# A change to a kernel

A Trainium2 kernel in raw Bass. Each change is traced through the code before it is run; then its result is given, and at the end why.

## The inputs

The reference program's inputs, by name, type and shape:

~~~text
x: float32 [1250, 768]
src: int32 [21250]
dst: int32 [21250]
edge_weight1: float32 [21250, 1]
L0_gnn_W_ah: float32 [768, 768]
L0_gnn_b_ah: float32 [768]
L0_gnn_W0: float32 [768, 768]
L0_gnn_a_src0: float32 [4, 192]
L0_gnn_a_dst0: float32 [4, 192]
L0_gnn_b0: float32 [768]
L0_gnn_W1: float32 [768, 768]
L0_gnn_a_src1: float32 [4, 192]
L0_gnn_a_dst1: float32 [4, 192]
L0_gnn_b1: float32 [768]
L0_gnn_W2: float32 [768, 768]
L0_gnn_a_src2: float32 [4, 192]
L0_gnn_a_dst2: float32 [4, 192]
L0_gnn_b2: float32 [768]
L0_gnn_W_out: float32 [2304, 768]
L0_gnn_b_out: float32 [768]
L0_mix_w_qkv: float32 [2304, 768]
L0_mix_w_proj: float32 [768, 768]
L0_mix_b_proj: float32 [768]
L0_mix_proj_mat: float32 [256, 64]
L0_ffn_switch_w: float32 [768, 8]
L0_ffn_switch_b: float32 [8]
L0_ffn_w1: float32 [8, 768, 384]
L0_ffn_b1: float32 [8, 384]
L0_ffn_w2: float32 [8, 384, 768]
L0_ffn_b2: float32 [8, 768]
~~~

## The kernel

This version passes the check below. Parts that the changes do not touch are left out, as marked.

~~~python
import itertools
from contextlib import ExitStack
import concourse.bass as bass
from concourse import mybir
ALU = mybir.AluOpType
ACT = mybir.ActivationFunctionType
AX = mybir.AxisListType
F32 = mybir.dt.float32
BF16 = mybir.dt.bfloat16
I32 = mybir.dt.int32
U32 = mybir.dt.uint32
U16 = mybir.dt.uint16
N, D, E = 1250, 768, 21250
P = 128
NT = -(-N // P)
KD = D // 128
LAYERS, GH, GC = 3, 4, 192
LH = LAYERS * GH
# ... lines 19 to 21 left out
HEADS, HD, FEATS = 12, 64, 256
PAIRS = HEADS // 2
# ... lines 24 to 42 left out
TURN = 32
# ... lines 44 to 51 left out
HALF = NT // 2
HN = HALF * P
SPLITS = NT // 2
ITEMS = 2 * SPLITS
HROWS = D // 2
WEIGHT_SETS = 5
# ... lines 58 to 64 stand in the diff
def tiles_of_slots(e):
    return -(-(e + 1) * CAP // SP)
def at(t):
# ... lines 68 to 73 left out
def in_step(stages, n):
    for i in range(n + max(lag for lag, _ in stages)):
# ... lines 76 to 79 left out
def paced(*tracks):
    live = [[iter(steps), rate, 0.0] for steps, rate in tracks]
    while live:
        for track in list(live):
            track[2] += track[1]
            while track[2] >= 1:
                track[2] -= 1
                for step in track[0]:
                    if step is None:
                        break
                    yield step
                else:
                    live.remove(track)
                    break
        yield None
# ... lines 95 to 143 left out
def projection_steps():
# ... lines 145 to 171 left out
    yield from k_tops(PAIRS - 1)
# ... lines 173 to 179 left out
def graph_steps(done):
    for _ in range(COUNT_DELAY):
        yield None
# ... lines 183 to 190 stand in the diff
            yield "ab_in", lh + 1
        for t in range(NT):
            yield "edge_max", NT * lh + t
# ... lines 194 to 207 stand in the diff
            yield "head_in", i // ITEMS + 1
        yield "edge_z", i
        yield "edge_exp", i
    def finish(i):
        if i % SPLITS == SPLITS - 1:
            yield "finish", i // SPLITS
    yield from in_step([(3, finish), (0, edge_exp), (1, lambda i: [("weigh", i)]), (2, lambda i: [("gather", i)])],
                       LH * ITEMS)
    yield "expert_setup", 0
def mix_order():
    return [(pair, kind, b) for pair in range(PAIRS)
# ... lines 219 to 234 stand in the diff
            for name, k in names:
                if kind == k:
                    yield name, pair, b
        return stage
# ... lines 239 to 254 stand in the diff
            yield "row_mm", 2 * u + half
# ... lines 256 to 261 stand in the diff
def weight_step(block, i):
    if 0 <= i - 2 < KD:
        yield "out_split", KD * block + i - 2
    if 0 <= i < KD:
        yield "out_load", KD * block + i
def node_layer(l):
    u0 = NT * (l + 1)
    def load(t):
        yield "row_in", u0 + t
        yield from weight_step(l + 2, t)
# ... lines 272 to 276 left out
def last_order():
# ... lines 278 to 280 left out
    def loads(t):
        yield "row_in", u0 + t
        if t in (2, 5, 8):
            yield "w1_in", t // 3
            yield "w2_in", t // 3
            yield "b2_in", t // 3
    def new_x(t):
        yield "row_mm", 2 * (u0 + t) + 1
        yield "new_x", t
        yield "new_norm", t
    def choose(t):
        yield "logits", t
        yield "route", t
# ... lines 294 to 307 stand in the diff
            while turned < tiles_of_slots(e):
                yield "slots_turn", turned
                if turned + 4 < ST:
# ... lines 311 to 313 left out
            if e + WEIGHT_SETS < EXPERTS:
                yield "w1_in", e + WEIGHT_SETS
# ... lines 316 to 323 left out
def whole_order():
    yield from first_order()
    done = set()
# ... lines 327 to 332 left out
    def wait_ge(self, name, value):
        if self.passed.get(name, 0) < value:
            self.engine.wait_ge(self.signals[name], TAKEN_OVER[name][1] + value if name in TAKEN_OVER else value)
            self.passed[name] = value
# ... lines 337 to 339 left out
h_mm h_hi asd_in h_out0 h_out1 h_out2 as_turned as_row as_rows_out as_low_in feats_zero feats_in feats_hi feats_lo
v_set v_mm v_copy v_out0 v_out1 qk_mm qk_square qk_hi qk_lo norm_mm diag_in qk_out0 qk_out1 top_mm k_max top_v top_pe
tab_in0 tab_in1 counted count_copied count_turned absent_in ab_in0 ab_in1 edge_max shift_v shift_turned
shift_out node_bias node_out0 node_out1 slot_zeroed mix_bias_in x_biased b1_in bo_in switch_in w1_in0
# ... lines 344 to 348 left out
""".split()
TAKEN_OVER = {
    "shift_in0": ("x_in0", 80), "shift_in1": ("x_in1", 80),
    "bg_in0": ("a_in0", 64), "bg_in1": ("bias_col_in", 16), "v_in0": ("tab_in0", 160),
    "v_in1": ("tab_in1", 160), "q_in0": ("v_out0", 80), "q_in1": ("v_out1", 80), "att_out0": ("qk_out0", 96),
    "att_out1": ("qk_out1", 96), "out_in0": ("ab_in0", 96), "out_in1": ("ab_in1", 96), "row_in0": ("w_in0", 224),
    "row_in1": ("w_in1", 224), "x_again0": ("a_in1", 32), "x_again1": ("w_in2", 224), "mixed_out0": ("h_out0", 160),
    "mixed_out1": ("h_out1", 160),
    "dash_mm": ("x1_mm", 18), "out_mm": ("h_mm", 60), "row_turned": ("turned", 20), "row_mm": ("v_mm", 20),
    "gather_mm": ("qk_mm", 36), "acc_done": ("norm_mm", 36), "feat_used": ("top_mm", 60),
    "f_turned": ("count_turned", 20), "logit_mm": ("as_turned", 10), "hid_mm": ("asd_in", 30),
    "mix_exp": ("x1_relu", 18), "edge_exp": ("h_hi", 30), "acc_copied": ("qk_hi", 36), "att_scaled": ("x1_hi", 18),
    "out_hi": ("w_hi", 42), "row_hi": ("turned_hi", 20), "context_in": ("count_copied", 10), "edge_w": ("x1_lo", 18),
    "q_max": ("turned_lo", 20), "q_feat": ("qk_lo", 36), "out_lo": ("w_lo", 42),
    "row_lo": ("xn_ready", 10), "node_inv": ("wa_sum", 36), "att_inv": ("k_max", 60), "row_sum": ("edge_max", 120),
}
def program(nc, x, src_rows, dst_rows, src_cols, dst_cols, W_ah, b_ah, Wg, a_src, a_dst, bg, W_out, b_out,
            wT_qkv, wT_proj, b_proj, projT, switch_w, switch_b, w1, b1_cols, w2, b2, out):
    ctx = ExitStack()
    with ctx:
        T, V, A, G = nc.tensor, nc.vector, nc.scalar, nc.gpsimd
        sem = {name: ctx.enter_context(nc.semaphore(name)) for name in SIGNALS}
        sem.update({name: sem[first] for name, (first, _) in TAKEN_OVER.items()})
        bank = [ctx.enter_context(nc.psum_tensor(f"bank{i}", [128, 512], F32)) for i in range(8)]
# ... lines 373 to 375 left out
        h_rows = dram("h_rows", (LAYERS, N, GH, HW))
        as_rows = dram("as_rows", (8 * LAYERS, N))
# ... lines 378 to 386 left out
        cursor = [base]
# ... lines 388 to 392 left out
        def put(name, shape, dt=F32):
            t = nc.alloc_sbuf_tensor_at(name, shape, dt, offset=cursor[0])
            cursor[0] += size(shape, dt)
            return t
# ... lines 397 to 407 left out
        cursor[0] = over
# ... lines 409 to 416 left out
        cursor[0] = over
# ... lines 418 to 428 left out
        assert cursor[0] <= after_count
        r_a = cursor[0] = after_count
        xs = put("xs", [P, NT, D])
        r_b = cursor[0]
        cursor[0] = r_a
        x1T = [put(f"x1T_{p}", [128, KD, N], BF16) for p in ("hi", "lo")]
        assert cursor[0] <= r_b
        cursor[0] = r_a
        absent = put("absent", [P, NT, N], BF16)
# ... lines 438 to 453 stand in the diff
        assert cursor[0] <= r_b
        cursor[0] = r_b
        wacc = put("wacc", [P, NT, D])
        x2 = wacc
# ... lines 458 to 463 stand in the diff
        qT = [put(f"qT{i}", [128, 2, N], BF16) for i in range(2)]
        vs = [put(f"vs{i}", [P, NT, 2, HD + 1]) for i in range(2)]
        assert cursor[0] <= r_c
        cursor[0] = r_c
        wg = [[put(f"wg{i}_{p}", [128, KD, WIDE], BF16) for p in ("hi", "lo")] for i in range(2)]
        r_d = cursor[0]
        cursor[0] = r_c
        wv = [put(f"wv_{p}", [128, KD, D], BF16) for p in ("hi", "lo")]
        tab = [[put(f"tab{i}{j}", [P, N], U16) for j in range(TABLES)] for i in range(2)]
        count16 = [put(f"count16_{i}", [P, N], BF16) for i in range(2)]
        assert cursor[0] <= r_d
        cursor[0] = r_c
# ... lines 476 to 480 left out
        cursor[0] = r_c
# ... lines 482 to 484 left out
        cursor[0] = r_c
# ... lines 486 to 488 left out
        cursor[0] = r_d
# ... lines 490 to 497 left out
        after = cursor[0]
        cursor[0] = r5
        wq = [[put(f"wq{i}_{p}", [128, KD, 128], BF16) for p in ("hi", "lo")] for i in range(2)]
        sq = [put(f"sq{i}", [128, 4 * P]) for i in range(3)]
        v_out = [put(f"v_row{i}", [P, PAIRS, 2, HD + 1]) for i in range(2)]
        qk_out = [put(f"qk_row{i}", [128, 2, N], BF16) for i in range(2)]
        kmax, top = put("kmax", [P, PAIRS * NT]), put("top", [128, 4])
        pf = put("pf", [128, 2 * FEATS])
        r_e = max(after, cursor[0])
        cursor[0] = r_d
# ... lines 508 to 514 stand in the diff
        qf = [put(f"qf{i}", [128, 2 * MT, P]) for i in range(4)]
        context = put("context", [128, MT, 2, HD + 1])
        q_max, q_shift = put("q_max", [P, NT, 2]), put("q_shift", [P, NT, 2])
        inv = put("inv", [P, 2, 2])
        assert cursor[0] <= after_features
        cursor[0] = after_features
        hb1 = put("hb1", [P, NT, HW])
        rb1 = [put(f"shift_b1{j}", [P, N]) for j in range(2)]
        assert cursor[0] <= r_e
        cursor[0] = r_e
        h_out = [put(f"h_row{i}", [P, GH, HW]) for i in range(3)]
        r_f = cursor[0]
        cursor[0] = r_e
        hb = [put("hb0", [P, NT, HW]), hb1]
        bgh = [put(f"bgh{i}", [P, GC]) for i in range(2)]
        assert cursor[0] <= r_f
        cursor[0] = after_features
        w1s.append(put("w1_1", [128, KD, F]))
        w2s.append(put("w2_1", [128, KF, D]))
        r_turned = cursor[0]
        fT = [put(f"fT{i}", [128, KD, P]) for i in range(2)]
        b2r += [put(f"b2r{i}", [128, D]) for i in (1, 2)]
# ... lines 537 to 542 stand in the diff
        r_g = cursor[0]
        ab = [put(f"ab{i}", [P, N]) for i in range(2)]
        rb = [[put(f"shift_b0{j}", [P, N]) for j in range(2)], rb1]
        after = cursor[0]
        assert cursor[0] <= 229368
# ... lines 548 to 563 stand in the diff
        w1s += [put("w1_2", [128, KD, F]), w1_3, w1_4]
        w2s += [put("w2_2", [128, KF, D]), w2_3, w2_4]
        assert cursor[0] <= after
        cursor[0] = r_spent
        hT = [put(f"hT{i}", [128, KF, CAP]) for i in range(2)]
        assert cursor[0] <= over
        cursor[0] = r_d
        got = [put(f"got{i}", [P, D]) for i in range(6)] + sr
        assert cursor[0] <= after_features
# ... lines 573 to 601 left out
        def out_from(jj):
            block, k = divmod(jj, KD)
# ... lines 604 to 619 left out
        def row_bank(i):
            return 5 + (i % 3 if i < 2 * NT * LAYERS else i % 2)
# ... lines 622 to 624 left out
        def tensor_program(engine):
            pe = Waits(engine, sem)
            def three(out_ap, lhs, rhs, first, last, skip=False):
                T.matmul(out_ap, lhs[0], rhs[0], start=first, stop=False, skip_group_check=skip)
                T.matmul(out_ap, lhs[0], rhs[1], start=False, stop=False, skip_group_check=skip)
                return T.matmul(out_ap, lhs[1], rhs[0], start=False, stop=last, skip_group_check=skip)
# ... lines 631 to 639 left out
            def turn(t):
                R = rows(t)
                pe.wait_ge("pool_set", 2)
                pe.wait_ge("xn_ready", t + 1)
                for g in range(2):
                    i = 2 * t + g
                    pe.wait_ge("turned_lo", i - 1)
                    for k in range(3):
                        kk = 3 * g + k
# ... lines 649 to 682 left out
            def as_rows_(_):
                for t in range(NT):
                    R = rows(t)
                    pe.wait_ge("asd_in", NT * LAYERS)
# ... lines 687 to 689 left out
            def v(i):
                t, half = divmod(i, 2)
                R = rows(t)
                pe.wait_ge("asd_in", NT * LAYERS)
# ... lines 694 to 726 left out
            def k_top(i):
# ... lines 728 to 730 left out
                pe.wait_ge("k_max", i - 1)
                dash_into(4 + i % 2, qk_out[0], t).then_inc(sem["top_mm"], 1)
            def top_(_):
                pe.wait_ge("top_v", 1)
                T.transpose(bank[4][0:1, 0:P], top[0:P, 0:1], identP).then_inc(sem["top_pe"], 1)
# ... lines 736 to 770 left out
            def dash(pair, kind, b):
                parts = (kT if kind == "k" else qT)[pair % 2]
                pe.wait_ge(f"{kind}_in{pair % 2}", 16 * (pair // 2 + 1))
# ... lines 774 to 805 left out
            def q_out(pair, b):
# ... lines 807 to 809 left out
                for u in range(2):
# ... lines 811 to 814 left out
                    for hh in range(2):
                        for m in range(MT):
                            ins = T.matmul(ov[0:R, u, hh, :], qf[q % 4][:, hh * MT + m, 0:R], context[:, m, hh, :],
                                           start=u == 0 and hh == 0 and m == 0, stop=m == MT - 1,
                                           skip_group_check=True)
                    ins.then_inc(sem["out_mm"], 1)
            def row_turn(u):
                t = u % NT
                R = rows(t)
                pe.wait_ge("att_scaled", SPLITS * PAIRS)
                pe.wait_ge(f"row_in{u % 2}", 16 * (u // 2 + 1))
                for g in range(2):
                    i = 2 * u + g
# ... lines 828 to 834 stand in the diff
                u, half = divmod(i, 2)
                block, t = divmod(u, NT)
                R = rows(t)
                cs = slice(half * HROWS, (half + 1) * HROWS)
                pe.wait_ge("row_lo", 2 * u + 2)
                pe.wait_ge("row_sum", i - 2 if block < LAYERS else i - 1)
# ... lines 841 to 847 stand in the diff
                R = rows(t)
                pe.wait_ge("acc_copied", 3 * 2 * LH)
                pe.wait_ge("xf_ready", t + 1)
                for g in range(2):
                    pe.wait_ge("f_hi", 2 * t + g - 1)
                    for k in range(3):
                        kk = 3 * g + k
                        ins = T.transpose(bank[g][:, k * P:k * P + R], xf[0:R, t, kk * 128:(kk + 1) * 128], ident_of(t))
# ... lines 856 to 872 left out
            def beat_(t):
                R = rows(t)
                pe.wait_ge("ranks", 1 + RANK_STEPS * t + 2)
                pe.wait_ge("row_sum", 2 * NT * LAYERS)
# ... lines 877 to 882 left out
            def slots_turn(t):
                pe.wait_ge("row_sum", 2 * NT * (LAYERS + 1))
                pe.wait_ge(f"slots_in{t % 4}", 16 * (t // 4 + 1))
                for g in range(2):
                    pe.wait_ge("slots_lo" if g else "slots_hi", t)
                    for k in range(3):
                        kk = 3 * g + k
# ... lines 890 to 892 left out
            def hidden(e):
                pe.wait_ge("slots_hi", tiles_of_slots(e))
                pe.wait_ge("slots_lo", tiles_of_slots(e))
                pe.wait_ge(f"w1_in{e % WEIGHT_SETS}", 16 * (e // WEIGHT_SETS + 1))
# ... lines 897 to 903 left out
            def expert_out(e):
                pe.wait_ge("gelu", KF * (e + 1))
                pe.wait_ge(f"w2_in{e % WEIGHT_SETS}", 16 * (e // WEIGHT_SETS + 1))
# ... lines 907 to 921 left out
        def vector_program(engine):
# ... lines 923 to 929 left out
            def keys(_):
                ve.wait_ge("edge_cols_in", 32)
                V.scalar_tensor_tensor(key_c[:, :], cols[0][:, :], float(N), cols[1][:, :], ALU.mult,
                                       ALU.add).then_inc(sem["keys"], 1)
                ve.wait_ge("pool_set", 5)
                V.tensor_copy(spare[:, :], spare_i[:, :]).then_inc(sem["keys"], 1)
            def ln_stats(b):
# ... lines 937 to 950 left out
                V.tensor_scalar(v, v, LN_EPS, None, ALU.add).then_inc(sem["ln_stat"], 1)
# ... lines 952 to 958 left out
                V.tensor_scalar(u, u, -0.5, 1.5, ALU.mult, ALU.add).then_inc(sem["ln_stat"], 1)
                ve.wait_ge("ln_stat", n + 5)
                V.tensor_tensor(r, r, u, ALU.mult).then_inc(sem["ln_stat"], 1)
            def norm(t):
# ... lines 963 to 965 left out
                V.tensor_scalar(xn[t % 2][0:R, :], xs[0:R, t, :], stats[0:R, t, 12:13], stats[0:R, t, 14:15],
                                ALU.subtract, ALU.mult).then_inc(sem["xn_ready"], 1)
            def turn(t):
                R = rows(t)
                for g in range(2):
                    i = 2 * t + g
                    ks = slice(3 * g, 3 * g + 3)
# ... lines 973 to 980 left out
            def h_set(_):
                for b in h_out:
                    V.memset(b[:, :, :], 0.0).then_inc(sem["h_set"], 1)
                for i, b in enumerate(h_out):
                    ve.wait_ge("h_set", i + 1)
                    V.memset(b[:, :, GC:GC + 1], 1.0).then_inc(sem["h_set"], 1)
# ... lines 987 to 1001 left out
                    ins.then_inc(sem["wa_sum"], 1)
# ... lines 1003 to 1048 left out
            def feats_in(_):
# ... lines 1050 to 1078 left out
                V.tensor_reduce(kmax[0:R, i:i + 1], bank[4 + i % 2][0:R, :], AX.X, ALU.max).then_inc(sem["k_max"], 1)
            def top_(_):
# ... lines 1081 to 1087 left out
                ve.wait_ge("diag_in", 2 * PAIRS * NC)
                V.tensor_scalar(k_shift[:, :, :], diag[:, 1, :, :], top[0:P, 2:3], -1.0, ALU.add,
                                ALU.mult).then_inc(sem["top_v"], 1)
            def count_(t):
# ... lines 1092 to 1094 left out
                V.tensor_tensor(count[:, t, :], tb[0][:, :], tb[1][:, :], ALU.add).then_inc(sem["counted"], 1)
                ve.wait_ge("counted", 2 * t + 1)
                V.tensor_tensor(count[0:R, t, at(t)], count[0:R, t, at(t)], ident_of(t),
                                ALU.add).then_inc(sem["counted"], 1)
# ... lines 1099 to 1109 left out
            def edge_max(i):
# ... lines 1111 to 1114 left out
                ve.wait_ge("edge_max", i)
                V.tensor_tensor_reduce(out=junk[0:R, :], in0=ab[lh % 2][0:R, :], in1=absent[0:R, t, :],
                                       scale=1.0, scalar=-BIG, op0=ALU.add, op1=ALU.max,
                                       accum_out=m_col[0:R, lh, t:t + 1]).then_inc(sem["edge_max"], 1)
            def shifts(l):
                ls = slice(GH * l, GH * (l + 1))
                ad = asd[:, :, 8 * l + 4:8 * l + 8]
                ve.wait_ge("asd_in", NT * LAYERS)
                ve.wait_ge("edge_max", NT * GH * (l + 1))
                ve.wait_ge("shift_v", 4 * l)
                V.tensor_tensor(mz[:, :, :], m_col[:, ls, :].rearrange("p h t -> p t h"), ad,
                                ALU.add).then_inc(sem["shift_v"], 1)
# ... lines 1127 to 1135 left out
                ve.wait_ge("shift_out", 16 * (P // TURN) * l)
                V.transpose(shift_t[:, :, :].rearrange("p t h -> p (t h)"),
                            shift[:, :, :].rearrange("p t h -> p (t h)")).then_inc(sem["shift_turned"], 1)
            def edge_z(i):
# ... lines 1140 to 1143 left out
                ve.wait_ge("as_low_in", LAYERS)
# ... lines 1145 to 1159 left out
            def finish(H):
# ... lines 1161 to 1166 left out
                ins.then_inc(sem["node_inv"], 1)
                ve.wait_ge("node_inv", 2 * H + 1)
                for ws, R in groups:
                    ins = V.reciprocal(rinv[0:R, half, ws], rinv[0:R, half, ws])
                ins.then_inc(sem["node_inv"], 1)
# ... lines 1172 to 1187 left out
            def q_feat(pair, b):
                for u in range(2):
# ... lines 1190 to 1193 left out
                    ve.wait_ge("out_mm", q - 3)
                    V.tensor_scalar(qf[q % 4][:, :, 0:R],
                                    bank[5 + q % 2][:, 0:2 * MT * P].rearrange("p (n c) -> p n c", c=P)[:, :, 0:R], EPS,
                                    None, ALU.add).then_inc(sem["q_feat"], 1)
            def divide(pair, b):
                s = SPLITS * pair + b
                ov = bank[7][0:P, 0:4 * (HD + 1)].rearrange("p (u h d) -> p u h d", u=2, h=2)
                ve.wait_ge("out_mm", NT * pair + 2 * b + 2)
# ... lines 1202 to 1205 left out
                ins.then_inc(sem["att_inv"], 1)
            def out_split(jj):
                ve.wait_ge("out_hi", jj + 1)
                V.tensor_tensor(w_o[jj // KD % 2][1][:, jj % KD, :], st2[jj % 2][:, :],
                                w_o[jj // KD % 2][0][:, jj % KD, :], ALU.subtract).then_inc(sem["out_lo"], 1)
            def x_bias(u):
# ... lines 1212 to 1214 left out
                V.tensor_tensor(xr[u % 2][0:R, :], xr[u % 2][0:R, :], bp[0:R, :], ALU.add).then_inc(sem["x_biased"], 1)
            def row_turn(u):
                R = rows(u % NT)
                for g in range(2):
# ... lines 1219 to 1225 stand in the diff
                    else:
                        V.scalar_tensor_tensor(lo, ps, 0.0, hi, ALU.max, ALU.subtract).then_inc(sem["row_lo"], 1)
            def row_mm(i):
                u, half = divmod(i, 2)
                block, t = divmod(u, NT)
                R = rows(t)
                cs = slice(half * HROWS, (half + 1) * HROWS)
                b = bank[row_bank(i)][0:R, 0:HROWS]
                ve.wait_ge("row_mm", i + 1)
                if block == 0:
# ... lines 1236 to 1241 stand in the diff
                    ve.wait_ge("row_sum", i - 2 * NT + 1)
                    V.tensor_tensor(wacc[0:R, t, cs], b, wacc[0:R, t, cs], ALU.add).then_inc(sem["row_sum"], 1)
            def expert_setup(_):
# ... lines 1245 to 1249 left out
            def new_x(t):
# ... lines 1251 to 1253 left out
                ve.wait_ge("row_sum", 2 * (NT * LAYERS + t + 1))
                ve.wait_ge(f"mixed_in{t % 2}", 16 * (t // 2 + 1))
                V.scalar_tensor_tensor(xt, wacc[0:R, t, :], 0.0, mi[t % 2][0:R, :], ALU.max,
                                       ALU.add).then_inc(sem["x2"], 1)
# ... lines 1258 to 1262 left out
            def new_norm(t):
# ... lines 1264 to 1267 left out
                V.tensor_scalar(v, v, LN_EPS, None, ALU.add).then_inc(sem["x2_norm"], 1)
# ... lines 1269 to 1275 left out
                V.tensor_scalar(u, u, -0.5, 1.5, ALU.mult, ALU.add).then_inc(sem["x2_norm"], 1)
# ... lines 1277 to 1281 left out
            def logits(t):
# ... lines 1283 to 1285 left out
                V.tensor_tensor(lg[0:R, t, :], bank[2][0:R, 0:EXPERTS], sbias[0:R, :],
                                ALU.add).then_inc(sem["route_v"], 1)
            def route(t):
# ... lines 1289 to 1301 left out
                V.tensor_reduce(total, et, AX.X, ALU.add).then_inc(sem["route_v"], 1)
                ve.wait_ge("route_v", n + 6)
                V.reciprocal(prob, total).then_inc(sem["route_v"], 1)
            def rank(t):
                R = rows(t)
                n = 1 + RANK_STEPS * t
                lo, hi = t * P, t * P + R
                prob, which = pm[0:R, 1, t:t + 1], pm[0:R, 2, t:t + 1]
                if t == 0:
                    ve.wait_ge("row_mm", 2 * NT * LAYERS)
                    V.memset(signs[:, 0:1], 1.0)
                    V.memset(signs[:, 1:2], -1.0)
                    V.memset(cnt[:, :, :], 0.0).then_inc(sem["ranks"], 1)
# ... lines 1315 to 1317 left out
                V.tensor_scalar(mate[0:R, 0:hi], ro[0:R, 0:hi], which, None, ALU.is_equal).then_inc(sem["ranks"], 1)
# ... lines 1319 to 1328 left out
                V.scalar_tensor_tensor(win[0:R, 0:R], even[0:R, 0:R], 1.0, earlier[0:R, 0:R], ALU.mult, ALU.mult,
                                       accum_out=cnt[0:R, 2, t:t + 1]).then_inc(sem["ranks"], 1)
            def ranked(_):
                ve.wait_ge("ranks", RANK_STEPS * NT + 1)
                V.tensor_reduce(pm[:, 3, :], cnt[:, :, :].rearrange("p a t -> p t a"), AX.X,
                                ALU.add).then_inc(sem["slotted"], 1)
                ve.wait_ge("beat", NT - 1)
                ve.wait_ge("slotted", 1)
                V.tensor_tensor(pm[:, 3, 0:NT - 1], pm[:, 3, 0:NT - 1], bank[7][:, 0:NT - 1],
                                ALU.add).then_inc(sem["slotted"], 1)
                ve.wait_ge("slotted", 2)
                V.tensor_scalar(pm[:, 4, :], pm[:, 3, :], float(CAP), None, ALU.is_lt).then_inc(sem["slotted"], 1)
                V.scalar_tensor_tensor(pm[:, 5, :], pm[:, 2, :], float(EXPERTS * CAP), pm[:, 3, :], ALU.mult,
                                       ALU.add).then_inc(sem["slotted"], 1)
# ... lines 1343 to 1347 left out
                V.tensor_tensor(slot[:, 0, :], pm[:, 6, :], idx[:, :], ALU.add).then_inc(sem["slotted"], 1)
# ... lines 1349 to 1353 left out
            def dispatch(t):
                R = rows(t)
                ve.wait_ge("slotted", 10)
                V.scalar_tensor_tensor(x2[0:R, t, :], xf[0:R, t, :], pm[0:R, 6, t:t + 1], x2[0:R, t, :], ALU.mult,
                                       ALU.add).then_inc(sem["own"], 1)
# ... lines 1359 to 1363 left out
            def expert_out(e):
                ve.wait_ge(f"b2_in{e % 3}", 16 * (e // 3 + 1))
                for part, (r0, r1) in enumerate(PARTS):
# ... lines 1367 to 1369 left out
                    for half, cs in halves_of(D):
                        i = 4 * e + 2 * part + half
                        ve.wait_ge("out2_mm", i + 1)
                        V.tensor_tensor(orow[o][0:n, cs], bank[4 + i % 4][0:n, 0:HROWS], b2r[e % 3][0:n, cs],
                                        ALU.add).then_inc(sem["expert_row"], 1)
# ... lines 1375 to 1392 left out
        def scalar_program(engine):
# ... lines 1394 to 1409 left out
            def w_split(j):
                buf, parts = w_views(j)
                se.wait_ge(f"w_in{j % 3}", 16 * (j // 3 + 1))
                if 24 <= j < 30:
                    se.wait_ge("h_mm", 2 * NT * (LAYERS - 1))
# ... lines 1415 to 1418 left out
                A.activation(parts[0], buf, ACT.Copy).then_inc(sem["w_hi"], 1)
            def w_part(p):
# ... lines 1421 to 1426 left out
                se.wait_ge("wa_sum", 2 * p + 2)
                A.activation(parts[0], buf, ACT.Copy).then_inc(sem["w_hi"], 1)
            def x1(n):
# ... lines 1430 to 1435 left out
                A.activation(f, bank[n % 4][:, 0:c1 - c0], ACT.Relu, bias=b_col[:, m:m + 1]).then_inc(sem["x1_relu"], 1)
                se.wait_ge("x1_relu", n + 1)
                A.activation(x1T[0][:, m, c0:c1], f, ACT.Copy).then_inc(sem["x1_hi"], 1)
            def h(i):
                l, t = divmod(i, NT)
                R = rows(t)
                se.wait_ge("h_set", 6)
# ... lines 1443 to 1448 left out
            def feats_in(_):
                se.wait_ge("feats_in", 32)
                A.activation(feats[0][:, :], pf[:, :], ACT.Copy).then_inc(sem["feats_hi"], 1)
# ... lines 1452 to 1461 left out
            def qk(m):
# ... lines 1463 to 1467 left out
                A.activation(sq[m % 3][:, 0:c1 - c0], b, ACT.Square).then_inc(sem["qk_square"], 1)
# ... lines 1469 to 1471 left out
                A.activation(qk_out[n % 2][:, 0, c0:c1], b, ACT.Copy, scale=NORM).then_inc(sem["qk_hi"], 1)
            def count_(t):
                se.wait_ge("counted", 2 * t + 2)
                se.wait_ge("count_turned", 2 * (t - 1))
                A.activation(count16[t % 2][:, :], count[:, t, :], ACT.Copy).then_inc(sem["count_copied"], 1)
# ... lines 1477 to 1517 left out
            def k_exp(pair, b):
                exps(pair, "k", b)
                for u in range(2):
# ... lines 1521 to 1523 left out
                    A.activation(e, e, ACT.Relu, bias=eps[0:rows(t), :]).then_inc(sem["k_feat"], 1)
            def q_exp(pair, b):
                exps(pair, "q", b)
            def context_(pair, b):
# ... lines 1528 to 1530 left out
                se.wait_ge("out_mm", NT * pair)
# ... lines 1532 to 1534 left out
            def divide(pair, b):
                ov = bank[7][0:P, 0:4 * (HD + 1)].rearrange("p (u h d) -> p u h d", u=2, h=2)
                se.wait_ge(f"att_out{pair % 2}", 32 * (pair // 2))
                se.wait_ge("att_inv", SPLITS * pair + b + 1)
                for u in range(2):
                    R = rows(2 * b + u)
                    for hh in range(2):
                        ins = A.activation(att[pair % 2][0:R, 2 * b + u, hh * HD:(hh + 1) * HD], ov[0:R, u, hh, 0:HD],
                                           ACT.Copy, scale=inv[0:R, u, hh:hh + 1])
                ins.then_inc(sem["att_scaled"], 1)
            def out_split(jj):
# ... lines 1546 to 1554 stand in the diff
                R = rows(u % NT)
                se.wait_ge("row_mm", 2 * (u - 1))
# ... lines 1557 to 1563 stand in the diff
                se.wait_ge("x2_norm", 6 * t + 1)
                A.activation(stats3[:, t, 15:16], stats3[:, t, 13:14], ACT.Sqrt).then_inc(sem["x2_root"], 1)
            def f_turn(t):
                R = rows(t)
                se.wait_ge("logit_mm", t - 1)
                for g in range(2):
                    se.wait_ge("f_turned", 2 * t + g + 1)
                    A.activation(fT[t % 2][:, 3 * g:3 * g + 3, 0:R],
                                 bank[g][:, 0:3 * P].rearrange("p (k n) -> p k n", k=3)[:, :, 0:R],
                                 ACT.Copy).then_inc(sem["f_hi"], 1)
            def route(t):
                R = rows(t)
                se.wait_ge("route_v", ROUTE_STEPS * t + 3)
                A.activation(ex[0:R, t, :], ex[0:R, t, :], ACT.Exp).then_inc(sem["route_exp"], 1)
            def rank_turn(t):
                R = rows(t)
                se.wait_ge("row_mm", 2 * NT * LAYERS)
# ... lines 1581 to 1607 left out
            mine = dict(keys=keys, ln_stats=ln_stats, turn=turn, w_split=w_split, w_part=w_part, x1=x1, h=h,
                        feats_in=feats_in, v=v, qk=qk, count=count_, edge_exp=edge_exp, finish=finish, k_exp=k_exp,
# ... lines 1610 to 1615 left out
        def gpsimd_program(engine):
# ... lines 1617 to 1643 left out
            def place_(q):
                ge.wait_ge("table_zero", 32 * TABLES)
                ge.wait_ge("placed", q + 1)
                for c in range(q * CP, min((q + 1) * CP, CHUNKS)):
                    i = c % TABLES
                    ge.wait_ge(f"scatter{i}", 16 * (c // TABLES))
                    G.indirect_dma_start(tables[i], bass.IndirectOffsetOnAxis(place[:, c:c + 1], axis=0),
                                         amount16[:, c:c + 1], None, compute_op=ALU.add).then_inc(sem[f"scatter{i}"], 16)
            def finish(H):
# ... lines 1653 to 1655 left out
                ge.wait_ge("node_inv", 2 * H + 2)
# ... lines 1657 to 1668 left out
            def expert_setup(_):
                ge.wait_ge("node_out0", 16 * LH)
                ge.wait_ge("node_out1", 32 * LH)
# ... lines 1672 to 1696 left out
        def sync_program(engine):
            sy = Waits(engine, sem)
            S = nc.sync
            def edges_in(_):
                for i, d in enumerate((src_cols, dst_cols)):
                    S.dma_start(cols[i][:, :], d).then_inc(sem["edge_cols_in"], 16)
# ... lines 1703 to 1713 left out
            def a_in(l):
                sy.wait_ge("wa_sum", 2 * KD * (l - 1))
# ... lines 1716 to 1726 left out
            def feats_in(_):
                sy.wait_ge("feats_zero", 1)
                S.dma_start(pf[0:HD, 0:FEATS], projT).then_inc(sem["feats_in"], 16)
                S.dma_start(pf[HD:128, FEATS:2 * FEATS], projT).then_inc(sem["feats_in"], 16)
# ... lines 1731 to 1741 left out
            def count_(t):
                R = rows(t)
                sy.wait_ge("h_mm", 2 * NT * LAYERS)
# ... lines 1745 to 1751 left out
            def ab_in(lh):
                l, hh = head_of(lh)
                sy.wait_ge("as_rows_out", 16)
                sy.wait_ge("edge_max", NT * (lh - 1))
                S.dma_start(ab[lh % 2][:, :], as_rows[8 * l + hh, :].partition_broadcast(P)).then_inc(sem[f"ab_in{lh % 2}"], 16)
            def shifts(l):
                sy.wait_ge("shift_turned", l + 1)
                for g in range(P // TURN):
                    gs = slice(g * TURN, (g + 1) * TURN)
                    S.dma_start(shift_rows[l][:, :, gs],
                                shift_t[g * TURN:g * TURN + 2 * GH, :, :]).then_inc(sem["shift_out"], 16)
            def second_over():
                sy.wait_ge("top_v", 4)
                for i in range(2):
                    sy.wait_ge(f"qk_out{i}", 16 * PAIRS)
                    sy.wait_ge(f"v_out{i}", 16 * HALF)
                for i in range(3):
                    sy.wait_ge(f"h_out{i}", 16 * (NT * LAYERS // 3))
            def head_in(lh):
# ... lines 1771 to 1776 left out
                sy.wait_ge("shift_out", 16 * (P // TURN) * (l + 1))
# ... lines 1778 to 1793 left out
            def pair_in(pair):
                sy.wait_ge("qk_mm", NC * 2 * PAIRS)
                for i in range(2):
                    sy.wait_ge(f"qk_out{i}", 16 * (pair + 1))
                    sy.wait_ge(f"v_out{i}", 16 * HALF)
# ... lines 1799 to 1814 left out
                    S.dma_start(full, att[pair % 2][:, 0:FULL, :]).then_inc(sem[f"att_out{pair % 2}"], 16)
                    S.dma_start(rest, att[pair % 2][0:LAST, FULL, :]).then_inc(sem[f"att_out{pair % 2}"], 16)
            def mix_over():
# ... lines 1818 to 1831 stand in the diff
                block, t = divmod(u, NT)
                R = rows(t)
                sy.wait_ge("row_turned", 2 * (u - 1))
                if block == 0:
                    mix_over()
                    rows_from = attn_rows[at(t), :]
                else:
# ... lines 1839 to 1845 stand in the diff
            def mix_store(u):
                sy.wait_ge("row_sum", 2 * u + 2)
                S.dma_start(mixed_rows[at(u), :], xr[u % 2][0:rows(u), :]).then_inc(sem[f"mixed_out{u % 2}"], 16)
            def attention_over():
                sy.wait_ge("node_out0", 16 * LH)
                sy.wait_ge("node_out1", 32 * LH)
            def expert_setup(_):
# ... lines 1853 to 1859 left out
            def w1_in(e):
                i = e % WEIGHT_SETS
                if e == 2:
# ... lines 1863 to 1875 stand in the diff
            def b2_in(e):
                attention_over()
                sy.wait_ge("expert_row", 4 * (e - 2))
                S.dma_start(b2r[e % 3][:, :], b2[e].partition_broadcast(128)).then_inc(sem[f"b2_in{e % 3}"], 16)
            def new_x(t):
                R = rows(t)
                sy.wait_ge("mixed_out0", 16 * HALF)
                sy.wait_ge("mixed_out1", 16 * HALF)
# ... lines 1884 to 1892 left out
            mine = dict(edges_in=edges_in, x_in=x_in, w_load=w_load, w_part=w_part, a_in=a_in, h=h, as_rows=as_rows_,
                        feats_in=feats_in, v=v, qk_store=qk_store, count=count_, ab_in=ab_in, shifts=shifts,
                        head_in=head_in, finish=finish, pair_in=pair_in, divide=divide,
                        mix_bias=mix_bias, out_load=out_load, row_in=row_in, x_in2=x_in2,
                        mix_store=mix_store, expert_setup=expert_setup, out_bias_in=out_bias_in, w1_in=w1_in,
                        w2_in=w2_in, b2_in=b2_in, new_x=new_x, slots_in=slots_in, fetch=fetch_)
# ... lines 1899 to 1902 left out
        block = ctx.enter_context(nc.Block())
# ... lines 1904 to 1942 left out
~~~

## The check

Each version is built for the chip and then run in the instruction-level simulator with its race detector on. The run must end, and the outputs must be finite and agree with the reference within bounds. A version can fail by a data race, a semaphore race, a deadlock, NaN or inf, wrong values, a read of memory that it has not written, or a refusal by the build. The simulator fills memory that was never written with NaN and refuses most reads of bytes that still belong to an earlier tile.

## Change 1, to the kernel above

~~~diff
--- before.py
+++ after.py
@@ -58,7 +58,7 @@
 ROUTE_STEPS, RANK_STEPS = 7, 4
 OUT_ROWS = 4
 PARTS = ((0, 105), (105, 195))
-FIRST_EDGE_RATE, EDGE_RATE = 1.6, 1.3
+FIRST_EDGE_RATE, LATER_RATE = 0.9, 2
 COUNT_DELAY = 64
 def rows(t):
     return min(P, N - t * P)
@@ -183,8 +183,10 @@
     yield from in_step([(0, lambda t: [("count", t)]), (2, lambda t: [("absent", t)]),
                         (1, lambda t: [("count_turn", t)])], NT)
     yield "ab_in", 0
-    yield from paced((edge_layer(0), FIRST_EDGE_RATE))
-    yield from paced((attention_steps(), 1), (edge_steps(done), EDGE_RATE))
+    yield from paced((itertools.chain(edge_layer(0), edge_layer(1)), FIRST_EDGE_RATE))
+    while "mix" not in done:
+        yield None
+    yield from paced((attention_steps(), LATER_RATE), (last_edges(done), LATER_RATE))
 def edge_layer(l):
     for lh in range(GH * l, GH * (l + 1)):
         if lh + 1 < LH:
@@ -194,14 +196,11 @@
             yield None
     yield "shifts", l
     yield None
-def edge_steps(done):
-    for l in range(1, LAYERS):
-        yield from edge_layer(l)
+def last_edges(done):
+    yield from edge_layer(LAYERS - 1)
     done.add("edges")
 def attention_steps():
     def edge_exp(i):
-        if i == 0:
-            yield "head_in", 0
         if i == 3 * ITEMS:
             yield "slot_zero", 0
         if i % ITEMS == 4 and i // ITEMS + 1 < LH:
@@ -219,16 +218,14 @@
             for kind, n in (("k", SPLITS), ("q", SPLITS), ("", 3)) for b in range(n)]
 def mix_steps(done):
     order = mix_order()
-    weights = iter(range(KD + 2))
     def features(n):
         pair, kind, b = order[n]
         if kind == "k" and b == 2 and pair + 1 < PAIRS:
             yield "pair_in", pair + 1
         if kind:
             yield "dash", pair, kind, b
-        if pair == PAIRS - 1 and kind != "k" and "edges" in done:
-            for i in itertools.islice(weights, 1):
-                yield from weight_step(0, i)
+        if pair == PAIRS - 1 and kind == "q" and b == 0:
+            yield "head_in", 0
     def of(*names):
         def stage(n):
             pair, kind, b = order[n]
@@ -239,16 +236,13 @@
     yield from in_step([(5, of(("divide", "q"))), (1, of(("k_exp", "k"), ("q_exp", "q"))),
                         (3, of(("context", "k"), ("q_feat", "q"))), (2, of(("k_sum", "k"), ("q_turn", "q"))),
                         (0, features), (4, of(("q_out", "q")))], len(order))
-    while "edges" not in done:
-        yield None
-    for i in weights:
+    done.add("mix")
+    yield "mix_bias", 0
+    for i in range(KD + 2):
         yield from weight_step(0, i)
         yield None
-    yield "mix_bias", 0
-    yield None
     def load(u):
         yield "row_in", u
-        yield from weight_step(1, u)
     def project(u):
         yield "x_bias", u
         for half in range(2):
@@ -256,6 +250,11 @@
             yield None
     yield from in_step([(3, lambda u: [("mix_store", u)]), (0, load), (1, lambda u: [("row_turn", u), ("x_in2", u)]),
                         (2, project)], NT)
+    while "edges" not in done:
+        yield None
+    for i in range(KD + 2):
+        yield from weight_step(1, i)
+        yield None
     yield "out_bias_in", 0
     for l in range(LAYERS - 1):
         yield from node_layer(l)
@@ -294,14 +293,15 @@
     yield from in_step([(0, loads), (1, lambda t: [("row_turn", u0 + t)]), (2, lambda t: [("row_mm", 2 * (u0 + t))]),
                         (3, one("f_turn")), (4, one("rank_turn")), (5, one("beat")), (2, new_x), (3, choose),
                         (4, one("rank"))], NT)
+    yield "w1_in", 3
+    yield "w2_in", 3
     yield "ranked", 0
     for t in range(NT):
         yield "dispatch", t
     for t in range(4):
         yield "slots_in", t
-    for i in (3, 4):
-        yield "w1_in", i
-        yield "w2_in", i
+    yield "w1_in", 4
+    yield "w2_in", 4
     turned = 0
     for e in range(EXPERTS + 1):
         if e < EXPERTS:
@@ -438,16 +438,10 @@
         att1 = put("att1", [P, NT, 128])
         assert cursor[0] <= r_b
         cursor[0] = r_a
-        w_o = [[put(f"w_o0_{p}", [128, KD, D], BF16) for p in ("hi", "lo")]]
-        ar = [put(f"ar{i}", [P, D]) for i in range(2)]
-        aT = [[put(f"aT{i}_{p}", [128, KD, P], BF16) for p in ("hi", "lo")] for i in range(2)]
+        w_o = [[put(f"w_o1_{p}", [128, KD, D], BF16) for p in ("hi", "lo")]]
+        ar = [[], [put(f"ar{i}", [P, D]) for i in range(2)]]
+        aT = [[], [[put(f"aT{i}_{p}", [128, KD, P], BF16) for p in ("hi", "lo")] for i in range(2)]]
         assert cursor[0] <= r_b
-        cursor[0] = r_a
-        pr, ro = put("pr", [P, N]), put("ro", [P, N])
-        mate, won = put("mate", [P, N], BF16), put("won", [P, N], BF16)
-        even, win = put("even", [P, P], BF16), put("win", [P, P], BF16)
-        cnt = put("cnt", [P, 3, NT])
-        signs = put("signs", [P, 2], BF16)
         cursor[0] = r_a
         w1_3, w2_3 = put("w1_3", [128, KD, F]), put("w2_3", [128, KF, D])
         sr = [put(f"sr{i}", [P, D]) for i in range(4)]
@@ -458,6 +452,12 @@
         r_c = cursor[0]
         cursor[0] = r_b
         xnT = [put(f"xnT_{p}", [128, KD, N], BF16) for p in ("hi", "lo")]
+        assert cursor[0] <= r_c
+        cursor[0] = r_b
+        ar[0] = [put(f"mix_ar{i}", [P, D]) for i in range(2)]
+        aT[0] = [[put(f"mix_aT{i}_{p}", [128, KD, P], BF16) for p in ("hi", "lo")] for i in range(2)]
+        bp = put("bp", [P, D])
+        xr = [put(f"xr{i}", [P, D]) for i in range(2)]
         assert cursor[0] <= r_c
         cursor[0] = r_b
         kT = [put(f"kT{i}", [128, 2, N], BF16) for i in range(2)]
@@ -508,7 +508,14 @@
         sT_low = put("sT_low", [128, KD // 2, SLOTS])
         after_features = cursor[0]
         cursor[0] = r_d
-        w_o.append([put(f"w_o1_{p}", [128, KD, D], BF16) for p in ("hi", "lo")])
+        w_o.insert(0, [put(f"w_o0_{p}", [128, KD, D], BF16) for p in ("hi", "lo")])
+        assert cursor[0] <= after_features
+        cursor[0] = r_d
+        pr, ro = put("pr", [P, N]), put("ro", [P, N])
+        mate, won = put("mate", [P, N], BF16), put("won", [P, N], BF16)
+        even, win = put("even", [P, P], BF16), put("win", [P, P], BF16)
+        cnt = put("cnt", [P, 3, NT])
+        signs = put("signs", [P, 2], BF16)
         assert cursor[0] <= after_features
         cursor[0] = r_d
         ef = [put(f"ef{i}", [P, 2, FEATS]) for i in range(4)]
@@ -537,6 +544,8 @@
         assert cursor[0] <= r_f
         cursor[0] = r_f
         att = [put("att0", [P, NT, 128]), att1]
+        cursor[0] = r_f
+        st2 = [put(f"st2_{i}", [128, D]) for i in range(2)]
         shift = put("shift", [P, NT, TURN])
         shift_t = put("shift_t", [P, NT, TURN])
         mz, ms = put("mz", [P, NT, GH]), put("ms", [P, NT, GH])
@@ -548,16 +557,10 @@
         cursor[0] = r_f
         as_row_sb = put("as_row", [8 * LAYERS, N])
         cursor[0] = r_f
-        st2 = [put(f"st2_{i}", [128, D]) for i in range(2)]
-        assert cursor[0] <= r_g
-        cursor[0] = r_f
         orow = [put(f"orow{i}", [128, D]) for i in range(2)]
         assert cursor[0] <= r_g
         cursor[0] = r_turned
         orow += [put(f"orow{i}", [128, D]) for i in (2, 3)]
-        cursor[0] = r_g
-        bp = put("bp", [P, D])
-        xr = [put(f"xr{i}", [P, D]) for i in range(2)]
         cursor[0] = r_g
         bo = put("bo", [P, D])
         cursor[0] = r_g
@@ -828,7 +831,7 @@
                     pe.wait_ge("row_lo", i - 1)
                     for k in range(3):
                         kk = 3 * g + k
-                        ins = T.transpose(bank[3 + i % 2][:, k * P:k * P + R], ar[u % 2][0:R, kk * 128:(kk + 1) * 128],
+                        ins = T.transpose(bank[3 + i % 2][:, k * P:k * P + R], ar[u >= NT][u % 2][0:R, kk * 128:(kk + 1) * 128],
                                           ident_of(t))
                     ins.then_inc(sem["row_turned"], 1)
             def row_mm(i):
@@ -841,7 +844,7 @@
                 ws = w_o[block % 2]
                 for k in range(KD):
                     pe.wait_ge("out_lo", KD * block + k + 1)
-                    ins = three(bank[row_bank(i)][0:R, 0:HROWS], [a[:, k, 0:R] for a in aT[u % 2]],
+                    ins = three(bank[row_bank(i)][0:R, 0:HROWS], [a[:, k, 0:R] for a in aT[u >= NT][u % 2]],
                                 [w[:, k, cs] for w in ws], k == 0, k == KD - 1)
                 ins.then_inc(sem["row_mm"], 1)
             def f_turn(t):
@@ -1219,7 +1222,7 @@
                     i = 2 * u + g
                     ks = slice(3 * g, 3 * g + 3)
                     ps = bank[3 + i % 2][:, 0:3 * P].rearrange("p (k n) -> p k n", k=3)[:, :, 0:R]
-                    hi, lo = (a[:, ks, 0:R] for a in aT[u % 2])
+                    hi, lo = (a[:, ks, 0:R] for a in aT[u >= NT][u % 2])
                     ve.wait_ge("row_hi", i + 1)
                     if u < NT:
                         V.tensor_tensor(lo, ps, hi, ALU.subtract).then_inc(sem["row_lo"], 1)
@@ -1236,6 +1239,8 @@
                     ve.wait_ge("x_biased", u + 1)
                     V.tensor_tensor(xr[u % 2][0:R, cs], b, xr[u % 2][0:R, cs], ALU.add).then_inc(sem["row_sum"], 1)
                 elif block == 1:
+                    ve.wait_ge("mixed_out0", 16 * HALF)
+                    ve.wait_ge("mixed_out1", 16 * HALF)
                     ve.wait_ge("bo_in", 16)
                     V.tensor_tensor(wacc[0:R, t, cs], b, bo[0:R, cs], ALU.add).then_inc(sem["row_sum"], 1)
                 else:
@@ -1546,9 +1551,9 @@
                 se.wait_ge(f"out_in{jj % 2}", 16 * (jj // 2 + 1))
                 block = jj // KD
                 if block == 0:
+                    se.wait_ge("out_mm", NT * PAIRS)
+                if block == 1:
                     se.wait_ge("edge_max", NT * LH)
-                if block == 1:
-                    se.wait_ge("out_mm", NT * PAIRS)
                 se.wait_ge("row_mm", 2 * NT * (block - 1))
                 A.activation(w_o[block % 2][0][:, jj % KD, :], st2[jj % 2][:, :], ACT.Copy).then_inc(sem["out_hi"], 1)
             def row_turn(u):
@@ -1557,7 +1562,7 @@
                 for g in range(2):
                     i = 2 * u + g
                     se.wait_ge("row_turned", i + 1)
-                    A.activation(aT[u % 2][0][:, 3 * g:3 * g + 3, 0:R],
+                    A.activation(aT[u >= NT][u % 2][0][:, 3 * g:3 * g + 3, 0:R],
                                  bank[3 + i % 2][:, 0:3 * P].rearrange("p (k n) -> p k n", k=3)[:, :, 0:R],
                                  ACT.Copy if u < NT else ACT.Relu).then_inc(sem["row_hi"], 1)
             def new_norm(t):
@@ -1818,14 +1823,13 @@
                 for i in range(2):
                     sy.wait_ge(f"att_out{i}", 32 * (PAIRS // 2))
             def mix_bias(_):
-                sy.wait_ge("edge_max", NT * LH)
+                sy.wait_ge("out_mm", NT * PAIRS)
                 S.dma_start(bp[:, :], b_proj.partition_broadcast(P)).then_inc(sem["mix_bias_in"], 16)
             def out_bias_in(_):
-                sy.wait_ge("x_biased", NT)
+                sy.wait_ge("edge_max", NT * LH)
                 S.dma_start(bo[:, :], b_out.partition_broadcast(P)).then_inc(sem["bo_in"], 16)
             def out_load(jj):
                 sy.wait_ge("att_out0", 32 * (PAIRS // 2))
-                sy.wait_ge("shift_out", 16 * (P // TURN) * LAYERS)
                 sy.wait_ge("out_lo", jj - 1)
                 S.dma_start(st2[jj % 2][:, :], out_from(jj)).then_inc(sem[f"out_in{jj % 2}"], 16)
             def row_in(u):
@@ -1839,7 +1843,7 @@
                     sy.wait_ge("node_out0", 16 * GH * block)
                     sy.wait_ge("node_out1", 32 * GH * block)
                     rows_from = node_rows[at(t), (block - 1) * D:block * D]
-                S.dma_start(ar[u % 2][0:R, :], rows_from).then_inc(sem[f"row_in{u % 2}"], 16)
+                S.dma_start(ar[u >= NT][u % 2][0:R, :], rows_from).then_inc(sem[f"row_in{u % 2}"], 16)
             def x_in2(u):
                 sy.wait_ge(f"mixed_out{u % 2}", 16 * (u // 2))
                 S.dma_start(xr[u % 2][0:rows(u), :], x[at(u), :]).then_inc(sem[f"x_again{u % 2}"], 16)
@@ -1863,13 +1867,15 @@
                     sy.wait_ge("row_sum", 2 * NT * 2)
                     for half in range(2):
                         sy.wait_ge(f"mixed_out{half}", 16 * HALF)
-                if e in (3, 4):
+                if e == 3:
+                    sy.wait_ge("row_mm", 2 * NT * (LAYERS + 1))
+                if e == 4:
                     slots_over()
                 sy.wait_ge("hid_mm", KF * (e - WEIGHT_SETS + 1))
                 S.dma_start(w1s[i][:, :, :], w1[e].rearrange("(k p) f -> p k f", p=128)).then_inc(sem[f"w1_in{i}"], 16)
             def w2_in(e):
                 i = e % WEIGHT_SETS
-                if e in (3, 4):
+                if e == 4:
                     slots_over()
                 sy.wait_ge("out2_mm", 4 * (e - WEIGHT_SETS + 1))
                 S.dma_start(w2s[i][:, :, :], w2[e].rearrange("(k p) d -> p k d", p=128)).then_inc(sem[f"w2_in{i}"], 16)
~~~

### Trace

1. Hunks in order.
- Constants: `LATER_RATE` replaces `EDGE_RATE`.
- `graph_steps`: edge layers 0 and 1 are chained. After "mix" is in `done`, the attention steps are paced with `last_edges`.
- `attention_steps` and `mix_steps`: `head_in` 0 moves into the last pair. Block 0 (`mix_bias`, `out_load`, `row_in`, `x_in2`, `mix_store`) no longer waits for "edges". Block 1's weights follow "edges".
- Last order: `w1_in` 3 and `w2_in` 3 are earlier.
- Layout: w_o1, ar[1] and aT[1] at r_a. mix_ar, mix_aT, bp and xr at r_b. w_o0 and the rank buffers at r_d. st2 at r_f, in front of shift.
- Engines: `ar`/`aT` are indexed by `u >= NT`. Vector `row_mm` gains mixed_out waits. `out_split`, `mix_bias`, `out_bias_in`, `out_load`, `w1_in` and `w2_in` get changed waits.

2. r_b region. mix_ar 6144 + mix_aT 6144 + bp 3072 + xr 6144 = 21504 bytes, inside wacc's 30720. Could bp land on a live qT or vs? `mix_bias` waits `out_mm` at 10*6 = 60. The last q_out matmul follows every dash and context matmul on TensorE, whose matmuls complete in program order. mix_ar and xr are written after `mix_over`. Closed by `sy.wait_ge("out_mm", NT * PAIRS)`.

3. wacc over xr. The first block 1 write waits mixed_out0 and mixed_out1 at 16*5 each, all ten stores. Those stores follow the last row_sum of block 0, so bp, mix_aT and mix_ar are spent too.

4. r_a region. absent is read until edge_max 120. ar[1] is filled by `row_in` of block 1, behind `out_bias_in`'s edge_max wait on the same queue. w_o1 is written by `out_split` behind `if block == 1: se.wait_ge("edge_max", NT * LH)`. Memory is protected.

5. r_d region. w_o0 holds blocks 0 and 2. `rank` waits row_mm 60, the end of block 2, before it writes cnt and signs; block 3 uses w_o1. `w1_in(3)` waits row_mm 80, the end of block 3. `w2_in(3)` stands behind it on the queue.

6. r_f region. att0 is 10*128*4 = 5120 bytes and st2 is 6144, so shift now starts past both. The removed shift_out wait guarded shift's bytes, which st2 no longer touches; att0 is covered by `att_out0`. r_g rises by 1024; the total against 229368 cannot be formed, since `base` and many sizes are left out.

7. The removed wait also guarded a semaphore. `TAKEN_OVER` has `"out_in0": ("ab_in0", 96)` and `"out_in1": ("ab_in1", 96)`, and no hunk changes that table. ab_in0 is raised by `ab_in` for lh = 0, 2, 4, 6, 8, 10: 6*16 = 96. The takeover is sound only if all six have landed before the first `out_load`. Formerly `sy.wait_ge("shift_out", 16 * (P // TURN) * LAYERS)` gave that, since the third layer's shifts need all edge_max. Which wait gives it now? `out_load(0)` waits only `att_out0` and a negative `out_lo`.

8. First trip after mix. `done.add("mix")` is followed by `mix_bias` and `out_load(0)`. At that point ab_in(8) may have been issued, being the "lh + 1" of lh 7, but ab_in(10) belongs to `edge_layer(LAYERS - 1)`, which starts only once "mix" is in `done`. Suppose five ab_in0 transfers are issued: total 80. out_load(0) adds 16 to the same semaphore. The edge_max wait for head 8 wants 80, and out_load(0) waits for no `ab_in0` count: 64 + 16 from out_load(0) may also make 80. The Trainium skill's DMA page says completion is not FIFO per issuing engine, and that two DMAs in flight sharing one semaphore can let a wait pass early. Head 10's wait for 96 is met outright by 80 + 16 from out_load(0), without ab_in(10).

9. Does ab_in(8)'s consumer close this? Vector edge_max(80) is emitted in the last layer, after "mix". out_load(0) waits for no edge_max, so it is not ordered after that wait. The exact text of the edge_max wait is in left-out lines, but ab_in raises `ab_in{lh%2}` once per two heads and its reader needs 16*(lh//2+1). It may stay open.

10. Consequence further on. `out_split(0)` waits out_in0 at 16, which is 96 + 16 = 112. The semaphore has 80 + 16 = 96 until ab_in(10). `out_load(2)` waits `out_lo` 1, which needs out_split(0). It comes at about tick 2 of the weights. ab_in(10) comes at about step 10 of the last layer, near tick 5 at rate 2 if the outer pacing is about even (those lines are left out). Then the sync queue stops at out_load(2) with ab_in(10) behind it, and nothing can move. So a hang is likely as well, but only after the ambiguous increment and wait.

11. Is this the only such pair? `"row_sum": ("edge_max", 120)` too. Block 0's row_mm now adds row_sum while edge_max may be near 100. `mix_store(0)` waits 122. `out_bias_in` and `out_split` of block 1 wait 120, which mixed counts could reach; TensorE's row_mm(3) waits 121. Before the change every row_sum came after edge_max 120. Same fault class, reached later.

12. Remaining: `head_in(0)` waits shift_out 64. Layer 0's roughly 41 steps at 0.9 take about 46 ticks, and head_in(0) stands near item 70 of mix, which itself follows the projection. It looks ordered, though the outer pacing is unseen. Block 1's list index by a boolean is legal. PSUM banks are unchanged.

13. Weighing. The memory moves are each guarded. The reuse of ab_in0/ab_in1 for out_in0/out_in1 is broken: increments from `out_load` and from the last layer's `ab_in` are unordered on one semaphore with waits that either can meet. That event precedes the stall at out_load(2), which depends partly on unseen pacing. Forecast: a semaphore race is reported first, with deadlock as the nearest alternative.

Verdict before the run: it fails with a semaphore race (chance of passing: 4 in 100).

### Result

The version deadlocked.

~~~text
DeadlockException: Deadlock detected!
simulate(): machine quiescent with 58 timeline(s) still parked — deadlock:
  core 0 I-11246: parked on SemWait { wait: SyncWait { sync_type: semaphore, id: 121, ant_name: Some("w_hi"), wait_mode: sem_ge_imm, wait_value: Some(43), wait_reg: None }, receive_overhead_ns: 7 }
  core 0 I-14398: parked on SemWait { wait: SyncWait { sync_type: semaphore, id: 168, ant_name: Some("ab_in0"), wait_mode: sem_ge_imm, wait_value: Some(112), wait_reg: None }, receive_overhead_ns: 4 }
  core 0 I-16121: parked on SemWait { wait: SyncWait { sync_type: semaphore, id: 125, ant_name: Some("wa_sum"), wait_mode: sem_ge_imm, wait_value: Some(38), wait_reg: None }, receive_overhead_ns: 35 }
[cut]
~~~

## Trying a fix

Step 10 found the stall: `ab_in0` at 112 is scalar `out_split(0)`, `w_hi` at 43 is vector `out_split(0)`, `wa_sum` at 38 is GpSimd `finish(0)` behind it. The list is cut. Step 11's `row_sum` takeover has the same fault. All three need signals finished before block 0.

~~~diff
--- before.py
+++ after.py
@@ -352,5 +352,5 @@
     "bg_in0": ("a_in0", 64), "bg_in1": ("bias_col_in", 16), "v_in0": ("tab_in0", 160),
     "v_in1": ("tab_in1", 160), "q_in0": ("v_out0", 80), "q_in1": ("v_out1", 80), "att_out0": ("qk_out0", 96),
-    "att_out1": ("qk_out1", 96), "out_in0": ("ab_in0", 96), "out_in1": ("ab_in1", 96), "row_in0": ("w_in0", 224),
+    "att_out1": ("qk_out1", 96), "out_in0": ("h_out2", 160), "out_in1": ("feats_in", 32), "row_in0": ("w_in0", 224),
     "row_in1": ("w_in1", 224), "x_again0": ("a_in1", 32), "x_again1": ("w_in2", 224), "mixed_out0": ("h_out0", 160),
     "mixed_out1": ("h_out1", 160),
@@ -361,5 +361,5 @@
     "out_hi": ("w_hi", 42), "row_hi": ("turned_hi", 20), "context_in": ("count_copied", 10), "edge_w": ("x1_lo", 18),
     "q_max": ("turned_lo", 20), "q_feat": ("qk_lo", 36), "out_lo": ("w_lo", 42),
-    "row_lo": ("xn_ready", 10), "node_inv": ("wa_sum", 36), "att_inv": ("k_max", 60), "row_sum": ("edge_max", 120),
+    "row_lo": ("xn_ready", 10), "node_inv": ("wa_sum", 36), "att_inv": ("k_max", 60), "row_sum": ("h_set", 6),
 }
 def program(nc, x, src_rows, dst_rows, src_cols, dst_cols, W_ah, b_ah, Wg, a_src, a_dst, bg, W_out, b_out,
~~~

`h_out2` ends at 160, as `second_over` waits; `feats_in` ends at 32 from two transfers and `h_set` at 6. All three are spent before block 0, so weights and edge heads no longer share counts, and no semaphore is added. The risks are that `head_in(0)` does not call `second_over`, which is left out, that an unseen line raises one of these signals again, or that the overlap of `w_o0` and `inv`, or the unseen pacing, hides a second fault. Chance of passing: 77 in 100.

The patched version passed the check.

The run confirms that the three new bases end the deadlock and that their finished counts serve in this order; the patched version was not run on a chip. The patch cures the fault and gives up no overlap and no part of the change. The `row_sum` hunk was not run alone, so no run proves that the old base of 120 on `edge_max` fails.

## Why change 1 failed

The rule comes from the code: a name in `TAKEN_OVER` is sound if all the increments counted in its base have arrived before its own begin. Short of that, one of its own increments is still safe beside a wait on the old name if it is ordered after that wait, or after the increments that the wait counts; but each wait on the new name still needs the whole base. Before the change, `while "edges" not in done` in the emission order and the `shift_out` wait in `out_load` made the whole base arrive first. A chip would hang too: the Trainium skill's page on debugging hangs names unsatisfiable semaphore waits as a usual cause.

The trace in hindsight. Steps 7, 8 and 10 had the cause. Step 13 went wrong. It said the ambiguous wait "precedes the stall at out_load(2)", without checking whether any wait that the vector queue reaches before `out_split(0)` is in fact ambiguous; no race was reported. Step 10 closed on the same unchecked claim ("only after the ambiguous increment and wait"), and both steps made the stall hang on `out_load(2)`.

A shorter cycle was printed. `sy.wait_ge("edge_max", NT * (lh - 1))` gives 90 for `ab_in(10)`, so ten head 8 steps must pass the vector queue first, while `out_split(0)` is emitted two weight steps after "mix". That it comes before the last of those ten rests on the outer pacing, whose lines are left out. That 112 cannot be met without the sixth `ab_in` should have ranked deadlock first. The unordered sharing of `ab_in0` is a real weakness, but no run shows it as a race.

Step 11's second fault, `row_sum` on `edge_max` with base 120, is real by the code. Its effect alone was not run, and the patched version does not have it.

To carry over. When a change moves work earlier, check each taken-over semaphore: if the base counts increments that are now issued later, add up what can arrive and follow who must release the rest, since a wait above that sum closes a cycle whenever the missing increments depend on work queued behind it.
